# A change to a kernel

A Trainium2 kernel in raw Bass. Each change is traced through the code before it is run; then its result is given, and at the end why.

## The inputs

From the reference program:

~~~python
kernel_name = 'mk_sandwich_d1_jaxref_r8_9cdc19'
_drawn_inputs = setup_inputs
def setup_inputs(seed: int=0):
    np.random.seed(seed)
    _w = jnp.asarray
    def _L0_attn_setup():
        import jax, jax.numpy as jnp
        import numpy as np
        EPS = 1e-08
        def rms_norm(x, scale):
            d = x.shape[-1]
            norm = jnp.linalg.norm(x, ord=2, axis=-1, keepdims=True)
            rms = norm * d ** (-0.5)
            return scale * (x / (rms + EPS))
        key = jax.random.key(seed)
        ks = jax.random.split(key, 4)
        B, N, C, H = (2, 256, 128, 16)
        hd = C // H
        x = jax.random.normal(ks[0], (B, N, C), dtype=jnp.float32)
        Wqkv = jax.random.normal(ks[1], (C, 3 * C), dtype=jnp.float32) * C ** (-0.5)
        Wproj = jax.random.normal(ks[2], (C, C), dtype=jnp.float32) * C ** (-0.5)
        bproj = jnp.zeros((C,), dtype=jnp.float32)
        q_scale = jnp.ones((hd,), dtype=jnp.float32)
        k_scale = jnp.ones((hd,), dtype=jnp.float32)
        return {'x': x, 'Wqkv': Wqkv, 'Wproj': Wproj, 'bproj': bproj, 'q_scale': q_scale, 'k_scale': k_scale}
    _L0_attn_in = _L0_attn_setup()
    def _L0_ffn_setup():
        import jax, jax.numpy as jnp
        import numpy as np
        E, K = (8, 2)
        DM, DE = (128, 352)
        B, S = (1, 256)
        EPS = 1e-06
        def _rmsnorm(x, w):
            var = jnp.mean(jnp.square(x), axis=-1, keepdims=True)
            return x * jax.lax.rsqrt(var + EPS) * w
        key = jax.random.key(seed)
        kx, kg, k1, k2, k3 = jax.random.split(key, 5)
        def kaiming_uniform(k, shape, fan_in):
            bound = 1.0 / np.sqrt(fan_in)
            return jax.random.uniform(k, shape, jnp.float32, -bound, bound)
        return {'x': jax.random.normal(kx, (B, S, DM), jnp.float32), 'gate_w': kaiming_uniform(kg, (E, DM), DM), 'rms_w': jnp.ones((DM,), jnp.float32), 'W1': kaiming_uniform(k1, (E, DE, DM), DE * DM), 'W2': kaiming_uniform(k2, (E, DE, DM), DE * DM), 'W3': kaiming_uniform(k3, (E, DM, DE), DM * DE)}
    _L0_ffn_in = _L0_ffn_setup()
    _d = {'L0_attn_x': _L0_attn_in['x'], 'L0_attn_Wqkv': _L0_attn_in['Wqkv'], 'L0_attn_Wproj': _L0_attn_in['Wproj'], 'L0_attn_bproj': _L0_attn_in['bproj'], 'L0_attn_q_scale': _L0_attn_in['q_scale'], 'L0_attn_k_scale': _L0_attn_in['k_scale'], 'L0_ffn_gate_w': _L0_ffn_in['gate_w'], 'L0_ffn_rms_w': _L0_ffn_in['rms_w'], 'L0_ffn_W1': _L0_ffn_in['W1'], 'L0_ffn_W2': _L0_ffn_in['W2'], 'L0_ffn_W3': _L0_ffn_in['W3']}
    _x0 = _d['L0_attn_x']
    _d['L0_attn_x'] = jax.random.normal(jax.random.fold_in(jax.random.key(seed), 1), (4, 512, 128), dtype=_x0.dtype)
    del _x0
    return _d
def setup_inputs(seed=0):
    import zlib
    import numpy as np
    out = dict(_drawn_inputs(seed))
    spreads = {'L0_attn_bproj': (0.0, 0.1),
     'L0_attn_q_scale': (1.0, 0.2),
     'L0_attn_k_scale': (1.0, 0.2),
     'L0_ffn_rms_w': (1.0, 0.6)}
    factors = {'L0_ffn_gate_w': 47.621, 'L0_ffn_W1': 44.297, 'L0_ffn_W2': 43.579, 'L0_ffn_W3': 43.438}
    for name, (base, spread) in spreads.items():
        noise = np.random.default_rng([zlib.crc32(name.encode()), seed]).standard_normal(out[name].shape)
        drawn = base * np.exp(spread * noise) if base else spread * noise
        out[name] = jnp.asarray(drawn.astype(out[name].dtype))
    for name, factor in factors.items():
        out[name] = (out[name] * factor).astype(out[name].dtype)
    return out
~~~

## The kernel

This version passes the check below. Parts that the changes do not touch are left out, as marked.

~~~python
import concourse.bass as bass
from concourse import mybir
from contextlib import ExitStack
F32 = mybir.dt.float32
F16 = mybir.dt.float16
U32 = mybir.dt.uint32
ALU = mybir.AluOpType
ACT = mybir.ActivationFunctionType
AX = mybir.AxisListType
P = 128
B, N, C = 4, 512, 128
T = N // P
H, HD = 16, 8
G = H // 4
E, DE = 8, 352
PARTS = [(0, 128), (128, 128), (256, 96)]
TILES = E * len(PARTS)
UNITS = G * T
SLOTS = TILES
SAFE = 80.0
MAGIC = 0x5F3759DF
LN_EPS, QK_EPS, FFN_EPS = 1e-5, 1e-8, 1e-6
SPAN = 16
def slot_of(unit):
    return unit * SPAN // UNITS
UNITS_OF = [[u for u in range(UNITS) if slot_of(u) == s] for s in range(SLOTS)]
GROUP_END = {slot_of(T * (g + 1)): g for g in range(G)}
GROUP_NORM = {s + 1: g for s, g in GROUP_END.items()}
MISC = {0: ["logits"], 5: ["xT"], 6: ["qkv0", "qkv1"], 7: ["qkv2", "qkv3"],
        SPAN + 1: ["aT"], SPAN + 2: ["proj"], SPAN + 3: ["stack0"], SPAN + 4: ["stack1", "stack2"],
        SPAN + 5: ["stack3"], SPAN + 7: ["yT"]}
for s, g in GROUP_NORM.items():
    MISC[s] = [f"oT{g}"] + MISC.get(s, [])
PREP_LN, PREP_XN, PREP_SQUARES, PREP_GUESS, PREP_ROOT, PREP_INV, PREP_NORM, PREP_LOW = (
    2, 4, 8, 9, 10, 11, 14, 15)
PREP_V = [SPAN + 1, SPAN + 2]
POST_Z, POST_X1, POST_MOMENTS, POST_V, POST_Y = (SPAN + n for n in (2, 3, 4, 5, 6))
TOP2, RESIDUAL, ROUTE = 2, 0, 4
SPLIT = [5, 7]
def final_slots(att):
    return (0, 0, 1) if att is not None else (1, 1, 3)
WARM_FOR_X, WARM_FOR_QK, WARM_FOR_PROBS, WARM_FOR_Y = 4, 1, 1, 4
LAG = 2
CUT = 2
PREP_USES = ["xT", "qkv0", "qkv1", "qkv2", "qkv3"]
STACKS = [f"stack{t}" for t in range(T)]
ALL_USES = [name for slot in sorted(MISC) for name in MISC[slot] if name not in STACKS]
POST_USES = [name for name in ALL_USES if name not in PREP_USES]
N_PREP, N_ALL = len(PREP_USES), len(ALL_USES)
assert ALL_USES[0] == "logits"
START_DVE = (1, 3)
CREDIT = 4
def upto(n):
    return n + CREDIT
def spread(ap, axis, n):
    shape = list(ap.shape)
    shape[axis] = n
    return ap.broadcast_to(shape)
class Uses:
    def __init__(self, b, prep):
        self.b, self.alone = b, b is None
        self.base = 0 if b is None else b * N_ALL + N_PREP - 1
        self.names = PREP_USES if b is None else ALL_USES if prep else POST_USES
    def __getitem__(self, name):
        if isinstance(self.b, int) and self.b == B:
            return self.base - N_PREP + self.names.index(name)
        return self.base + self.names.index(name)
class Steps:
    def __init__(self, eng, sem, b, per, done=0):
        self.eng, self.sem, self.b, self.per, self.n = eng, sem, b, per, done
    def do(self, instruction):
        self.n += 1
        assert self.n <= self.per
        instruction.then_inc(self.sem, 1)
    def wait(self):
        self.eng.wait_ge(self.sem, self.b * self.per + self.n)
def layers(nc, x, wqkv, wproj, bproj, q_scale, k_scale, gate_wT, rms_w, w1T, w2T, w3T, out):
    with ExitStack() as ctx:
        def sb(name, shape, dt=F32):
            return ctx.enter_context(nc.sbuf_tensor(name, shape, dt))
        def sem(name):
            return ctx.enter_context(nc.semaphore(name))
        stream = sb("stream", [P, B * T, C])
        wqkv_sb = sb("wqkv_sb", [P, 3 * C])
        wproj_sb = sb("wproj_sb", [P, C])
        bproj_sb = sb("bproj_sb", [P, C])
        proj_sums = sb("proj_sums", [P, 2])
        proj_means = sb("proj_means", [P, 2])
        wproj_c = sb("wproj_c", [P, C])
        bproj_c = sb("bproj_c", [P, C])
        bproj_hi = sb("bproj_hi", [P, T, C], F16)
        bproj_lo = sb("bproj_lo", [P, T, C], F16)
        share = sb("share", [P, P], F16)
        rms_sb = sb("rms_sb", [P, C])
        qs_sb = sb("qs_sb", [P, H * HD])
        ks_sb = sb("ks_sb", [P, H * HD])
        qks = sb("qks", [P, H * HD])
        w_raw = sb("w_raw", [P, 2, E * DE])
        w_hi = sb("w_hi", [P, 2, E * DE], F16)
        w_lo = sb("w_lo", [P, 2, E * DE], F16)
        w3_raw = sb("w3_raw", [P, E, len(PARTS), C])
        w3_hi = sb("w3_hi", [P, E, len(PARTS), C], F16)
        w3_lo = sb("w3_lo", [P, E, len(PARTS), C], F16)
        gw = sb("gw", [P, E])
        gw_hi = sb("gw_hi", [P, E], F16)
        gw_lo = sb("gw_lo", [P, E], F16)
        ident = sb("ident", [P, P])
        ident16 = sb("ident16", [P, P], F16)
        expert_no = sb("expert_no", [P, E])
        half = sb("half", [P, 1])
        magic = sb("magic", [P, T * 2 * H], U32)
        neg_half = sb("neg_half", [P, T])
        qks_neg = sb("qks_neg", [P, H * HD])
        qks_abs = sb("qks_abs", [P, H * HD])
        qks_max = sb("qks_max", [P, 1])
        shift0 = sb("shift0", [P, 1])
        shift = sb("shift", [P, 1])
        held_dve = sb("held_dve", [P, 1])
        warm = sb("warm", [P, 1])
        held_pool = sb("held_pool", [P, T])
        stats = sb("stats", [P, T, 6])
        moments = sb("moments", [P, T, 2])
        var_eps = sb("var_eps", [P, T])
        rstd = sb("rstd", [P, T])
        xn = sb("xn", [P, T, C])
        xnT = sb("xnT", [P, N])
        qkv = sb("qkv", [P, T, 3 * C])
        squares = sb("squares", [P, T, 2 * C])
        ssq = sb("ssq", [P, T * 2 * H])
        msq = sb("msq", [P, T * 2 * H])
        guess = sb("guess", [P, 2, T * 2 * H], U32)
        newton = sb("newton", [P, 5, T * 2 * H])
        rms = sb("rms", [P, T * 2 * H])
        rms_eps = sb("rms_eps", [P, T * 2 * H])
        inv = sb("inv", [P, T * 2 * H])
        qn = sb("qn", [P, T * H, HD])
        kn = sb("kn", [P, T, H * HD])
        kw = sb("kw", [P, T * H, HD])
        stack = sb("stack", [P, 2, T * H, 2, 2, HD], F16)
        qkT = sb("qkT", [P, 2 * G, N], F16)
        v_ext = sb("v_ext", [P, T * H, 32])
        PR = 8
        probs = sb("probs", [P, PR, N])
        oT = sb("oT", [P, N])
        recip = sb("recip", [P, T, 4])
        attn = sb("attn", [P, T, C])
        attnT = sb("attnT", [P, N])
        p_stats = sb("p_stats", [P, T, 6])
        p_moments = sb("p_moments", [P, T, 2])
        p_var = sb("p_var", [P, T])
        p_rstd = sb("p_rstd", [P, T])
        xin = sb("xin", [P, T, C])
        y_var = sb("y_var", [P, T])
        y_rstd = sb("y_rstd", [P, T])
        yv = sb("yv", [P, T, C])
        y_split = sb("y_split", [P, 2, T, C], F16)
        yT = sb("yT", [P, B, 2 * N], F16)
        logit = sb("logit", [P, T, E])
        top = sb("top", [P, T, E])
        top_at = sb("top_at", [P, T, E], U32)
        top_no = sb("top_no", [P, T, 2])
        gap = sb("gap", [P, T])
        e2 = sb("e2", [P, T])
        e_sum = sb("e_sum", [P, T])
        e_inv = sb("e_inv", [P, T])
        w_top = sb("w_top", [P, 2, T])
        w_a = sb("w_a", [P, T, E])
        w_b = sb("w_b", [P, T, E])
        route = sb("route", [P, T * E])
        th = sb("th", [P, 2, N])
        act2 = sb("act2", [P, 2, N])
        HR = 4
        hid = sb("hid", [P, HR, N])
        hid_hi = sb("hid_hi", [P, HR, N], F16)
        hid_lo = sb("hid_lo", [P, HR, N], F16)
        acc = sb("acc", [P, T, C])
        f_stats = sb("f_stats", [P, T, 6])
        f_moments = sb("f_moments", [P, T, 2])
        f_var = sb("f_var", [P, T])
        f_rstd = sb("f_rstd", [P, T])
        fn = sb("fn", [P, T, C])
        result = sb("result", [P, T, C])
        def banks_of(name, n):
            return ctx.enter_context(nc.psum_tensor(name, [P, n, N], F32))
        groups = [banks_of("bank01", 2), banks_of("bank2", 1), banks_of("bank34", 2)] + [
            banks_of(f"bank{i}", 1) for i in (5, 6, 7)]
        bank = [group[:, i, :] for group in groups for i in range(group.shape[1])]
        o_bank, misc = bank[2], bank[7]
        def score_banks(ffn):
            return bank[0:2] if ffn is not None else bank[0:2] + bank[3:5]
        up_banks = bank[3:5]
        def gate_banks(att):
            return bank[5:6] if att is not None else [bank[5], bank[0]]
        def down_banks(att):
            return bank[6:7] if att is not None else [bank[6], bank[1]]
        s_wqkv = sem("wqkv_in")
        s_x0, s_x, s_small, s_attn_w, s_ffn_w, s_w3 = (
            sem(n) for n in ("x0_in", "x_in", "small_in", "attn_w_in", "ffn_w_in", "w3_in"))
        s_id0, s_ident, s_ident16, s_const, s_vzero = (
            sem(n) for n in ("ident_zero", "ident", "ident16", "constants", "v_zero"))
        s_c = sem("constant_steps")
        s_split, s_w3_split, s_centred = sem("weights_split"), sem("w3_split"), sem("projection_centred")
        s_full, s_free = sem("misc_full"), sem("misc_free")
        s_qkt_full, s_qkt_free = sem("qkT_full"), sem("qkT_free")
        s_prep = sem("prep_steps")
        s_var, s_rstd = sem("prep_var"), sem("prep_rstd")
        s_xn, s_msq, s_rms = sem("xn_ready"), sem("msq_ready"), sem("rms_ready")
        s_qkn, s_high = sem("qk_normed"), sem("high_parts")
        s_stack, s_v = sem("stack_ready"), sem("v_ready")
        s_qk, s_exp, s_pv, s_o, s_attn = (
            sem(n) for n in ("scores_done", "probs_done", "pv_done", "o_copied", "attn_steps"))
        s_post, s_pvar, s_prstd, s_y = (
            sem(n) for n in ("post_steps", "post_var", "post_rstd", "y_ready"))
        s_gap, s_e2 = sem("gap_ready"), sem("e2_ready")
        s_up, s_gate, s_tanh, s_act, s_hid, s_dn, s_comb = (
            sem(n) for n in ("up_done", "gate_done", "tanh_done", "act_done", "hid_done", "down_done", "combined"))
        s_route, s_yv, s_yrstd, s_yhigh = sem("route_steps"), sem("yv_ready"), sem("y_rstd"), sem("y_high")
        s_hi_dve, s_hi_act, s_lo = sem("hid_high_dve"), sem("hid_high_act"), sem("hid_low")
        s_fin, s_fvar, s_frstd, s_result, s_out = (
            sem(n) for n in ("final_steps", "final_var", "final_rstd", "result_ready", "out_written"))
        block = ctx.enter_context(nc.Block())
        def misc_bank(name, att):
            if name in STACKS:
                t = int(name[-1])
                return bank[4 + t] if att is None else bank[t % 2]
            if att is None and name.startswith("qkv"):
                return bank[int(name[-1])]
            return misc
        def uses_of(att, prep, slots):
            return Uses(B, True) if att is None else Uses(att, prep is not None)
        def high_on_dve(k, att):
            return att is not None and k < SPAN
        def wait_for_high(eng, b, k, att):
            if high_on_dve(k, att):
                eng.wait_ge(s_hi_dve, b * SPAN + k + 1)
            else:
                eng.wait_ge(s_hi_act, b * (TILES - SPAN) + (k if att is None else k - SPAN) + 1)
        def wanted(name, att, ffn, prep):
            stage = ffn if name == "logits" else prep if name in PREP_USES + STACKS else att
            return stage is not None
        def early_and_late(s, att, ffn, prep):
            names = [n for n in MISC.get(s, ()) if wanted(n, att, ffn, prep)]
            n_late = 1 if names and (ffn is None or names[-1][0] not in "oy") else 0
            return names[:len(names) - n_late], names[len(names) - n_late:]
        def tile_of(ap, b, t):
            if isinstance(b, int):
                return ap[:, b * T + t, :]
            return ap[:, bass.ds(b * T + t, 1), :].rearrange("p a c -> p (a c)")
        def batch_of(ap, b):
            if isinstance(b, int):
                return ap[:, b, :]
            return ap[:, bass.ds(b, 1), :].rearrange("p a n -> p (a n)")
        def some(b):
            return not isinstance(b, int) or b > 0
        def iterations(start, run, eng):
            start()
            run(0, None, 1, None, range(SLOTS))
            run(1, 0, 2, None, range(CUT))
            with eng.Fori(1, B - 1) as b:
                run(b, b - 1, b + 1, None, range(CUT, SLOTS))
                run(b + 1, b, None, b - 1, range(CUT))
            run(B - 1, B - 2, None, None, range(CUT, SLOTS))
            run(None, B - 1, None, B - 2, range(SLOTS))
# ... lines 264 to 280 left out
            def store(b):
                sp.wait_ge(s_result, upto(b + 1))
                dst = out[b] if isinstance(b, int) else out[bass.ds(b, 1)].rearrange("a n c -> (a n) c")
                sp.dma_start(dst.rearrange("(t p) c -> p t c", p=P), result[:, :, :]).then_inc(s_out, 16)
            def run(att, ffn, prep, end, slots):
                if end is not None:
                    store(end)
# ... lines 288 to 291 left out
        def _(pool):
# ... lines 293 to 307 left out
            def norm_power(b, ready, done, src, dst, n, of):
                pool.wait_ge(ready, b * of + n + 1)
                pool.tensor_tensor(dst[:, :], src[:, :], neg_half[:, :], ALU.pow).then_inc(done, 1)
            def prep_v(b, uses, tiles):
                if some(b):
                    pool.wait_ge(s_pv, b * UNITS)
                pool.wait_ge(s_free, uses["qkv3"] + 1)
                held = held_pool[:, tiles[0]:tiles[0] + 1]
                pool.tensor_tensor(held, half[:, 0:1], half[:, 0:1], ALU.mult)
                for t in tiles:
                    ins = pool.tensor_copy(v_ext[:, t * H:(t + 1) * H, 0:HD],
                                           qkv[:, t, 2 * C:3 * C].rearrange("p (h c) -> p h c", c=HD))
                if T - 1 in tiles:
                    ins.then_inc(s_v, 1)
            def hidden_low(b, k, att):
                rows = PARTS[k % len(PARTS)][1]
                wait_for_high(pool, b, k, att)
                pool.tensor_tensor(hid_lo[0:rows, k % HR, :], hid[0:rows, k % HR, :],
                                   hid_hi[0:rows, k % HR, :], ALU.subtract).then_inc(s_lo, 1)
            def post_z(b):
                norm_power(b, s_pvar, s_prstd, p_var, p_rstd, 0, 2)
            def post_x1(b):
                pool.wait_ge(s_pvar, b * 2 + 2)
                pool.tensor_tensor(y_rstd[:, :], y_var[:, :], neg_half[:, :], ALU.pow).then_inc(s_yrstd, 1)
                norm_power(b, s_pvar, s_prstd, p_var, p_rstd, 1, 2)
            def split_w3():
                pool.wait_ge(s_w3, 48)
                parts = ((slice(0, P), slice(0, 2)), (slice(0, PARTS[2][1]), slice(2, 3)))
                for rows, part in parts:
                    pool.tensor_copy(w3_hi[rows, :, part, :], w3_raw[rows, :, part, :]).then_inc(s_w3_split, 1)
                for n, (rows, part) in enumerate(parts):
                    pool.wait_ge(s_w3_split, 2)
                    pool.tensor_tensor(w3_lo[rows, :, part, :], w3_raw[rows, :, part, :],
                                       w3_hi[rows, :, part, :], ALU.subtract).then_inc(s_w3_split, 1)
            def start():
                norm_power(0, s_var, s_rstd, var_eps, rstd, 0, 1)
                prep_v(0, Uses(None, True), range(T))
# ... lines 345 to 367 left out
        def _(pe):
            pe.wait_ge(s_ident, 1)
            def keep_warm(rounds, dst):
                with pe.Fori(0, rounds):
                    for _ in range(8):
                        pe.transpose(dst[:, 0:P], ident[:, :], ident[:, :])
# ... lines 374 to 376 left out
            def fill(uses, name):
                n = uses[name]
                if uses.alone:
                    n = min(n, 1)
                if not isinstance(n, int) or n > 0:
                    pe.wait_ge(s_free, n)
            def transposes(dst, src, what):
                for t in range(T):
                    ins = pe.transpose(dst[:, t * P:(t + 1) * P], src(t), what[:, :])
                return ins
            def misc_use(name, uses, att, prep, y_ffn=None):
                misc = misc_bank(name, att)
                misc16 = misc[:, :].bitcast(F16)
                if name == "xT":
                    pe.wait_ge(s_xn, prep + 1)
                    fill(uses, name)
# ... lines 393 to 429 left out
                elif name == "yT":
                    pe.wait_ge(s_y, att + 1)
                    fill(uses, name)
                    for s in range(2):
                        for t in range(T):
                            at = s * N + t * P
                            ins = pe.transpose(misc16[:, at:at + P], y_split[:, s, t, :], ident16[:, :])
                elif name == "logits":
                    fill(uses, name)
                    for t in range(T):
# ... lines 440 to 444 left out
            def scores(b, u, pair, banks):
                g, m = divmod(u, T)
                for j in (2 * pair, 2 * pair + 1):
                    n = 4 * u + j
                    if n >= len(banks):
                        pe.wait_ge(s_exp, b * 4 * UNITS + n - len(banks) + 1)
                    elif some(b):
                        pe.wait_ge(s_exp, b * 4 * UNITS)
                    r = slice(32 * j, 32 * j + 32)
                    pe.matmul(banks[n % len(banks)][:, :], qkT[r, G + g, m * P:(m + 1) * P], qkT[r, g, :],
                              start=True, stop=True).then_inc(s_qk, 1)
            def weighted(b, u):
                g, m = divmod(u, T)
                pe.wait_ge(s_exp, b * 4 * UNITS + 4 * u + 4)
                if u == 0:
                    pe.wait_ge(s_v, b + 1)
                if m == 0 and (g > 0 or some(b)):
                    pe.wait_ge(s_o, b * G + g)
                for j in range(4):
                    ins = pe.matmul(o_bank[32 * j:32 * j + 32, :], v_ext[:, m * H + 4 * g + j, :],
                                    probs[:, (4 * u + j) % PR, :], start=m == 0, stop=m == T - 1,
                                    skip_group_check=True)
                ins.then_inc(s_pv, 1)
            def expand(b, k, which, y_b, banks):
                e, i = divmod(k, len(PARTS))
                at, rows = e * DE + PARTS[i][0], PARTS[i][1]
                dst, done, used = banks[k % len(banks)], (s_up, s_gate)[which], (s_act, s_hid)[which]
                before = k + 1 - len(banks) if which == 0 else max(k + 1 - len(banks), 0)
                pe.wait_ge(used, upto(b * TILES + before))
                hi, lo = (w[:, which, at:at + rows] for w in (w_hi, w_lo))
                pe.matmul(dst[0:rows, :], hi, y_b[:, 0:N], start=True, stop=False)
                pe.matmul(dst[0:rows, :], hi, y_b[:, N:2 * N], start=False, stop=False)
                pe.matmul(dst[0:rows, :], lo, y_b[:, 0:N], start=False, stop=True).then_inc(done, 1)
# ... lines 478 to 490 left out
            def start():
                for name in PREP_USES + STACKS:
                    misc_use(name, Uses(None, True), None, 0)
                keep_warm(WARM_FOR_QK, bank[2])
            def run(att, ffn, prep, end, slots):
# ... lines 496 to 502 left out
                for s in slots:
# ... lines 504 to 507 left out
                    if ffn is not None:
                        if s == 0:
                            pe.wait_ge(s_free, uses["logits"])
                        expand(ffn, s, 0, y_ffn, up_banks)
                    if ffn is None and late == ["yT"]:
# ... lines 513 to 546 left out
        def _(act):
# ... lines 548 to 550 left out
            def copy_out(uses, name, dst, src):
                act.wait_ge(s_full, uses[name] + 1)
                act.activation(dst, src, ACT.Copy).then_inc(s_free, 1)
            def misc_use(name, uses, att, prep):
                misc = misc_bank(name, att)
                misc16 = misc[:, :].bitcast(F16)
                if name == "xT":
                    copy_out(uses, name, xnT[:, :], misc[:, :])
                elif name.startswith("qkv"):
                    if name == "qkv0" and some(prep):
                        act.wait_ge(s_v, prep)
                    t = int(name[3:])
# ... lines 563 to 572 left out
            def high_parts(b):
                for n, (dst, src) in enumerate(((stack[:, 0, :, 0, :, :], qn), (stack[:, 1, :, :, 0, :], kw))):
                    act.wait_ge(s_qkn, 2 * b + n + 1)
                    act.activation(dst, spread(src[:, :, :].rearrange("p n (a c) -> p n a c", a=1), 2, 2),
                                   ACT.Copy).then_inc(s_high, 1)
            def o_copy(b, g, uses):
                act.wait_ge(s_pv, b * UNITS + (g + 1) * T)
                if g > 0:
                    act.wait_ge(s_full, uses[f"oT{g - 1}"] + 1)
                act.activation(oT[:, :], o_bank[:, :], ACT.Copy).then_inc(s_o, 1)
# ... lines 583 to 600 left out
            def tanh(b, k):
                rows = PARTS[k % len(PARTS)][1]
                act.wait_ge(s_up, b * TILES + k + 1)
                act.wait_ge(s_act, upto(b * TILES + k - 1))
                act.activation(th[0:rows, k % 2, :], up_banks[k % 2][0:rows, :], ACT.Tanh, scale=0.5).then_inc(s_tanh, 1)
            def hidden_high(b, k, att):
                if high_on_dve(k, att):
                    return
                rows = PARTS[k % len(PARTS)][1]
                act.wait_ge(s_hid, upto(b * TILES + k + 1))
                act.wait_ge(s_dn, upto(b * TILES + k + 1 - HR))
                act.activation(hid_hi[0:rows, k % HR, :], hid[0:rows, k % HR, :], ACT.Copy).then_inc(s_hi_act, 1)
            def y_high(b):
                act.wait_ge(s_yrstd, b + 1)
                act.wait_ge(s_yv, b + 1)
                for t in range(T):
                    ins = act.activation(y_split[:, 0, t, :], yv[:, t, :], ACT.Copy, scale=y_rstd[:, t:t + 1])
                ins.then_inc(s_yhigh, 1)
            def start():
                for name in PREP_USES + STACKS:
                    if name == "stack0":
                        high_parts(0)
                    if name not in [f"stack{t}" for t in START_DVE]:
                        misc_use(name, Uses(None, True), None, 0)
# ... lines 625 to 659 left out
        def _(dve):
# ... lines 661 to 693 left out
            def split_weights(n):
                if n == 0:
                    dve.wait_ge(s_ffn_w, 48)
                    c.do(v.tensor_copy(gw_hi[:, :], gw[:, :]))
                    c.wait()
                    c.do(v.tensor_tensor(gw_lo[:, :], gw[:, :], gw_hi[:, :], ALU.subtract))
                v.tensor_copy(w_hi[:, n, :], w_raw[:, n, :]).then_inc(s_split, 1)
                dve.wait_ge(s_split, 2 * n + 1)
                v.tensor_tensor(w_lo[:, n, :], w_raw[:, n, :], w_hi[:, n, :], ALU.subtract).then_inc(s_split, 1)
            def moments_of(st, src, s_mom, mom, var, ready, both=None):
                for t in range(T):
                    st.do(v.bn_stats(s_mom[:, t, :], src(t)))
                st.wait()
                st.do(v.tensor_copy(held_dve[:, :], half[:, 0:1]))
                for t in range(T):
                    st.do(v.bn_aggr(mom[:, t, :], s_mom[:, t, :]))
                st.wait()
                if both is not None:
                    st.do(v.tensor_scalar(both[:, :], mom[:, :, 1], 1.0 + FFN_EPS, LN_EPS * FFN_EPS,
                                          ALU.mult, ALU.add))
                v.tensor_scalar(var[:, :], mom[:, :, 1], LN_EPS, None, ALU.add).then_inc(ready, 1)
            def normalised(st, dst, src, mom, r):
                for t in range(T):
                    st.do(v.tensor_scalar(dst(t), src(t), mom[:, t, 0:1], r[:, t:t + 1],
                                          ALU.subtract, ALU.mult))
            def prep_ln(b):
                st = Steps(dve, s_prep, b, PREP_STEPS)
                dve.wait_ge(s_x if some(b) else s_x0, 16)
                moments_of(st, lambda t: tile_of(stream, b, t), stats, moments, var_eps, s_var)
                return st
            def prep_xn(b, st):
                dve.wait_ge(s_rstd, b + 1)
                for t in range(T):
                    ins = v.tensor_scalar(xn[:, t, :], tile_of(stream, b, t), moments[:, t, 0:1],
                                          rstd[:, t:t + 1], ALU.subtract, ALU.mult)
                    if t < T - 1:
                        st.do(ins)
                st.wait()
                ins.then_inc(s_xn, 1)
            def prep_squares(b, st, uses):
                def square(t):
                    st.do(v.tensor_tensor(squares[:, t, :], qkv[:, t, 0:2 * C], qkv[:, t, 0:2 * C], ALU.mult))
                def by_head(t):
                    st.do(v.reduce_sum(ssq[:, t * 2 * H:(t + 1) * 2 * H],
                                       squares[:, t, :].rearrange("p (h c) -> p h c", c=HD), AX.X))
# ... lines 739 to 744 left out
                else:
                    dve.wait_ge(s_free, uses["qkv3"] + 1)
                    for t in range(T):
                        square(t)
# ... lines 749 to 752 left out
            def prep_guess(b, st):
                st.do(v.tensor_scalar(msq[:, :], ssq[:, :], 1.0 / HD, None, ALU.mult))
                st.wait()
                st.do(v.tensor_scalar(guess[:, 0, :], msq[:, :].bitcast(U32), 1, 0xFFFFFFFF,
                                      ALU.logical_shift_right, ALU.bitwise_xor))
                st.wait()
                st.do(v.tensor_copy(held_dve[:, :], half[:, 0:1]))
                st.do(v.tensor_tensor(guess[:, 1, :], guess[:, 0, :], magic[:, :], ALU.add))
                st.wait()
            def prep_root(b, st, n):
                root = newton[:, 1 + n, :] if n else guess[:, 1, :].bitcast(F32)
                st.do(v.tensor_tensor(newton[:, 0, :], msq[:, :], root, ALU.mult))
                st.wait()
                st.do(v.scalar_tensor_tensor(out=newton[:, 1, :], in0=newton[:, 0, :], scalar=-0.5,
                                             in1=root, op0=ALU.mult, op1=ALU.mult))
                st.wait()
                st.do(v.scalar_tensor_tensor(out=newton[:, 2 + n, :], in0=newton[:, 1, :], scalar=1.5,
                                             in1=root, op0=ALU.add, op1=ALU.mult))
                st.wait()
            def prep_inv(b, st):
                st.do(v.tensor_tensor(rms[:, :], msq[:, :], newton[:, 4, :], ALU.mult))
                st.wait()
                st.do(v.tensor_scalar(rms_eps[:, :], rms[:, :], QK_EPS, None, ALU.add))
                st.wait()
                st.do(v.reciprocal(inv[:, :], rms_eps[:, :]))
                st.wait()
            def prep_norm(b, st):
                by_head = inv[:, :].rearrange("p (t h a) -> p t h a", t=T, a=1)
                def by_rms(dst, first, h0):
                    return v.tensor_tensor(
                        dst, qkv[:, :, first:first + C].rearrange("p t (h c) -> p t h c", c=HD),
                        spread(by_head[:, :, h0:h0 + H, :], 3, HD), ALU.mult)
                by_rms(qn[:, :, :].rearrange("p (t h) c -> p t h c", t=T), 0, 0).then_inc(s_qkn, 1)
                st.do(by_rms(kn[:, :, :].rearrange("p t (h c) -> p t h c", c=HD), C, H))
                st.wait()
                v.tensor_tensor(kw[:, :, :].rearrange("p (t h) c -> p t (h c)", t=T), kn[:, :, :],
                                spread(qks[:, :].rearrange("p (a n) -> p a n", a=1), 1, T),
                                ALU.mult).then_inc(s_qkn, 1)
            def prep_low(b, st):
                dve.wait_ge(s_high, 2 * b + 1)
                q2 = spread(qn[:, :, :].rearrange("p n (a c) -> p n a c", a=1), 2, 2)
                k2 = spread(kw[:, :, :].rearrange("p n (a c) -> p n a c", a=1), 2, 2)
                q_hi, q_lo = stack[:, 0, :, 0, :, :], stack[:, 0, :, 1, :, :]
                k_hi, k_lo = stack[:, 1, :, :, 0, :], stack[:, 1, :, :, 1, :]
                st.do(v.tensor_tensor(q_lo, q2, q_hi, ALU.subtract))
                dve.wait_ge(s_high, 2 * b + 2)
                v.tensor_tensor(k_lo, k2, k_hi, ALU.subtract).then_inc(s_stack, 1)
                assert st.n == PREP_STEPS, st.n
            PREP_STEPS = (2 * T + 1) + (T - 1) + 2 * T + 4 + 3 * 3 + 3 + 1 + 1
            def o_norm(b, g, uses):
                dve.wait_ge(s_full, uses[f"oT{g}"] + 1)
                view = misc[:, :].rearrange("p (t j c) -> p t j c", t=T, c=32)
                v.reciprocal(recip[:, :, :], view[:, :, :, HD]).then_inc(s_attn, 1)
                dve.wait_ge(s_attn, b * G + g + 1)
                v.tensor_tensor(attn[:, :, 32 * g:32 * g + 32].rearrange("p t (j c) -> p t j c", c=HD),
                                view[:, :, :, 0:HD],
                                spread(recip[:, :, :].rearrange("p t (j a) -> p t j a", a=1), 3, HD),
                                ALU.mult).then_inc(s_free, 1)
            POST_STEPS = 2 * (2 * T + 1) + (T - 1) + 2
            TOP2_STEPS = 1 + T
            ROUTE_STEPS = TOP2_STEPS + 1 + T + 1 + 4 + 2 * T + 1
            def post_z(b, uses):
                st = Steps(dve, s_post, b, POST_STEPS)
                dve.wait_ge(s_full, uses["proj"] + 1)
                moments_of(st, lambda t: misc[:, t * C:(t + 1) * C], p_stats, p_moments, p_var, s_pvar)
                return st
            def post_x1(b, st):
                dve.wait_ge(s_prstd, 2 * b + 1)
                for t in range(T):
                    ins = v.scalar_tensor_tensor(out=tile_of(stream, b, t), in0=misc[:, t * C:(t + 1) * C],
                                                 scalar=p_rstd[:, t:t + 1], in1=tile_of(stream, b, t),
                                                 op0=ALU.mult, op1=ALU.add)
                    if t < T - 1:
                        st.do(ins)
                ins.then_inc(s_free, 1)
            def post_moments(b, st, uses):
                dve.wait_ge(s_free, uses["proj"] + 1)
                st.do(v.tensor_copy(held_dve[:, :], half[:, 0:1]))
                moments_of(st, lambda t: tile_of(stream, b, t), p_stats, p_moments, p_var, s_pvar, y_var)
            def post_v(b, st):
                for t in range(T):
                    ins = v.scalar_tensor_tensor(out=yv[:, t, :], in0=tile_of(stream, b, t),
                                                 scalar=p_moments[:, t, 0:1], in1=rms_sb[:, :],
                                                 op0=ALU.subtract, op1=ALU.mult)
                ins.then_inc(s_yv, 1)
            def post_y(b, st):
                dve.wait_ge(s_yhigh, b + 1)
                for t in range(T):
                    ins = v.scalar_tensor_tensor(out=y_split[:, 1, t, :], in0=yv[:, t, :],
                                                 scalar=y_rstd[:, t:t + 1], in1=y_split[:, 0, t, :],
                                                 op0=ALU.mult, op1=ALU.subtract)
                ins.then_inc(s_y, 1)
                assert st.n == POST_STEPS, st.n
            def top_2(b, uses):
                st = Steps(dve, s_route, b, ROUTE_STEPS)
                dve.wait_ge(s_full, uses["logits"] + 1)
                v.tensor_copy(logit[:, :, :], misc[:, 0:T * E].rearrange("p (t e) -> p t e", t=T)
                              ).then_inc(s_free, 1)
                dve.wait_ge(s_free, uses["logits"] + 1)
                st.do(v.tensor_copy(held_dve[:, :], half[:, 0:1]))
                for t in range(T):
                    st.do(v.max(top[:, t, :], logit[:, t, :]))
                st.wait()
                v.tensor_tensor(gap[:, :], top[:, :, 1], top[:, :, 0], ALU.subtract).then_inc(s_gap, 1)
                assert st.n == TOP2_STEPS
            def residual(b):
                dve.wait_ge(s_prstd, 2 * b + 2)
                for t in range(T):
                    v.tensor_scalar(xin[:, t, :], tile_of(stream, b, t), p_moments[:, t, 0:1],
                                    p_rstd[:, t:t + 1], ALU.subtract, ALU.mult)
# ... lines 863 to 916 left out
            FIN_STEPS = 3 * T + 1
            def final(b):
                dve.wait_ge(s_comb, upto((b + 1) * E))
                st = Steps(dve, s_fin, b, FIN_STEPS)
                moments_of(st, lambda t: acc[:, t, :], f_stats, f_moments, f_var, s_fvar)
            def final_add(b):
                st = Steps(dve, s_fin, b, FIN_STEPS, 2 * T + 1)
                dve.wait_ge(s_frstd, b + 1)
                normalised(st, lambda t: fn[:, t, :], lambda t: acc[:, t, :], f_moments, f_rstd)
                dve.wait_ge(s_out, upto(16 * b))
                st.wait()
                for t in range(T):
                    ins = v.tensor_tensor(result[:, t, :], fn[:, t, :], tile_of(stream, b, t), ALU.add)
                ins.then_inc(s_result, 1)
                assert st.n == FIN_STEPS
# ... lines 932 to 1011 left out
def kernel(L0_attn_x, L0_attn_Wqkv, L0_attn_Wproj, L0_attn_bproj, L0_attn_q_scale, L0_attn_k_scale,
# ... lines 1013 to 1016 left out
    def rows(a, repeat=1):
        return np.ascontiguousarray(np.broadcast_to(np.tile(np.asarray(a), repeat), (P, a.shape[0] * repeat)))
# ... lines 1019 to 1032 left out
    args = [nc.dram_tensor(f"in_{name}", a.shape, mybir.dt.from_np(a.dtype), kind="ExternalInput").ap()
            for name, a in arrays.items()]
    out = nc.dram_tensor("out_dram", (B, N, C), F32, kind="ExternalOutput").ap()
# ... lines 1036 to 1039 left out
~~~

## The check

Each version is built for the chip and then run in the instruction-level simulator with its race detector on. The run must end, and the outputs must be finite and agree with the reference within bounds. A version can fail by a data race, a semaphore race, a deadlock, NaN or inf, wrong values, a read of memory that it has not written, or a refusal by the build. The simulator fills memory that was never written with NaN and refuses most reads of bytes that still belong to an earlier tile.

## Change 1, to the kernel above

~~~diff
--- before.py
+++ after.py
@@ -26,13 +26,13 @@
 UNITS_OF = [[u for u in range(UNITS) if slot_of(u) == s] for s in range(SLOTS)]
 GROUP_END = {slot_of(T * (g + 1)): g for g in range(G)}
 GROUP_NORM = {s + 1: g for s, g in GROUP_END.items()}
-MISC = {0: ["logits"], 5: ["xT"], 6: ["qkv0", "qkv1"], 7: ["qkv2", "qkv3"],
+MISC = {0: ["logits"], 6: ["xT", "qkv0"], 7: ["qkv1", "qkv2"], 8: ["qkv3"], 99: ["qkv2", "qkv3"],
         SPAN + 1: ["aT"], SPAN + 2: ["proj"], SPAN + 3: ["stack0"], SPAN + 4: ["stack1", "stack2"],
         SPAN + 5: ["stack3"], SPAN + 7: ["yT"]}
 for s, g in GROUP_NORM.items():
     MISC[s] = [f"oT{g}"] + MISC.get(s, [])
 PREP_LN, PREP_XN, PREP_SQUARES, PREP_GUESS, PREP_ROOT, PREP_INV, PREP_NORM, PREP_LOW = (
-    2, 4, 8, 9, 10, 11, 14, 15)
+    3, 5, 8, 9, 10, 11, 14, 15)
 PREP_V = [SPAN + 1, SPAN + 2]
 POST_Z, POST_X1, POST_MOMENTS, POST_V, POST_Y = (SPAN + n for n in (2, 3, 4, 5, 6))
 TOP2, RESIDUAL, ROUTE = 2, 0, 4
~~~

### Trace

1. Hunk 1 moves "xT" from slot 5 to 6, "qkv1" to 7 and "qkv3" to 8. It adds key 99 with ["qkv2", "qkv3"]. It touches `MISC`, `ALL_USES`, `POST_USES`, `N_ALL`, the thresholds on `s_full` and `s_free`, and `misc` (bank 7).
Hunk 2 moves `PREP_LN` from 2 to 3 and `PREP_XN` from 4 to 5. It touches `s_prep`, `s_var`, `s_rstd`, `s_xn` and `xn`. `PREP_SQUARES` stays 8.

2. Constants: T=4, G=4, UNITS=16, SLOTS=TILES=24, SPAN=16, so `slot_of(u)`=u. `GROUP_END`={4:0, 8:1, 12:2, 16:3} and `GROUP_NORM`={5:0, 9:1, 13:2, 17:3}.

3. Old `ALL_USES`: logits, oT0, xT, qkv0 to qkv3, oT1, oT2, oT3, aT, proj, yT, so `N_ALL`=13. New, over `sorted(MISC)`: logits 0, oT0 1, xT 2, qkv0 3, qkv1 4, qkv2 5, qkv3 6, oT1 7, oT2 8, oT3 9, aT 10, proj 11, yT 12, then slot 99 adds qkv2 13 and qkv3 14. `N_ALL`=15. `names.index` returns the first match, so indices within one batch are unchanged. `POST_USES` drops the prep names and keeps 8 entries. `ALL_USES[0] == "logits"` still holds.

4. Is slot 99 ever executed? `iterations` passes only `range(SLOTS)`, `range(CUT)` and `range(CUT, SLOTS)`, and `early_and_late` reads `MISC.get(s, ())` for those s. The largest s is 23. A batch still performs 13 uses at most, while `self.base = b * N_ALL + N_PREP - 1` now steps by 15.

5. The bodies of `run`, parts of `start` and `misc_use`, and the initial credits are left out; the counts below use the printed increments and the constants of the passing code.

6. Counting `s_free` in the passing code. `start` performs the five `PREP_USES`, giving indices 0 to 4. For batch 0, base = 4, and "logits" is not wanted since ffn is None. So oT0 is 5, and `fill` waits `s_free` >= 5, matching five earlier frees. Twelve uses follow, indices 5 to 16 (yT = 4+12), leaving the count at 17. Batch 1's old base is 13+4 = 17, which agrees exactly, so stacks add nothing to this count and there is no spare credit of 2.

7. The same count after the change. Batch 0 has base 4 and identical indices, so `run(0, None, 1, None, range(SLOTS))` ends with `s_free` and `s_full` at 17. Batch 1 has base 15+4 = 19. In `run(1, 0, 2, None, range(CUT))`, slot 0, PE's `misc_use("logits")` calls `fill`, which does `pe.wait_ge(s_free, n)` with n = 19. PE's `run` also has `pe.wait_ge(s_free, uses["logits"])` before `expand` when `s == 0`, the same 19.

8. Can anything raise `s_free` from 17 to 19? The printed increments are in `copy_out`, `o_norm`, `post_x1` and `top_2`. `top_2` waits `s_full >= uses["logits"] + 1` = 20. `o_norm` for batch 1 waits `s_full >= 19+1+1` = 21. `copy_out` of xT waits 22, and `post_x1` follows `post_z`, which waits 19+11+1 = 31. `s_full` follows PE's fills, and PE is stopped at slot 0. No increment can come; PE waits for ever, DVE stops at `top_2`, and ACT stops at `tanh`, waiting `s_up` >= 1. Later trips would be short by 4 (b=2: 34 against 30) and 6 (b=3: 49 against 43) but are never reached.

9. Does batch 0 fail earlier? `PREP_XN`=5 comes before xT at slot 6. `prep_xn` waits `s_rstd >= b+1` after `prep_ln` at slot 3, and PE waits `pe.wait_ge(s_xn, prep + 1)` before transposing `xn`. That order is kept by semaphores.

10. Slot 8 now holds both qkv3 and `prep_squares`, which waits `s_free >= uses["qkv3"] + 1` = 11. With ffn None, `early_and_late` makes qkv3 late in slot 8. PE's fill needs `s_free` >= 10, which ACT's copy of qkv2 in slot 7 supplies. ACT's copy of qkv3 then gives 11. A cycle would need PE or ACT to wait in slot 8 on DVE work placed after `prep_squares`; DVE's next free is `o_norm` of oT1 in slot 9, which waits `s_full` >= 12. The printed lines show no cycle, and one in the unseen lines would also be a hang.

11. Bank 7 is still handed over one use at a time in the same order, through `fill` and the increments of `s_free`, with unchanged indices within one batch. No operand, shape or allocation changes, and the step asserts do not depend on slots.

12. Batch 0 keeps its numbering and its guarded accesses, so no race is found ahead of the stall. The wait for `s_free` >= 19 with only 17 increments available holds on every schedule, at slot 0 of batch 1. The version is expected to build and then deadlock there.

Verdict before the run: it deadlocks (chance of passing: 2 in 100).

### Result

The version deadlocked.

~~~text
DeadlockException: Deadlock detected!
simulate(): machine quiescent with 6 timeline(s) still parked — deadlock:
  Core 0: PE waits for ACT, ACT waits for PE.
  The program has branches, so an instruction said to be still to come may never run.
  Core 0: PE is stuck at I-823 (EventSemaphore, just before kernel.py:475): misc_free (Sem117) is 17 and must be >= 19. ACT I-3657 (Activation, kernel.py:553) would add 1, but comes 88 instructions after I-3481, where ACT is stuck; 21 more instructions would add to it.
  Core 0: ACT is stuck at I-3481 (EventSemaphore, just before kernel.py:605): up_done (Sem141) is 0 and must be >= 1. PE I-826 (Matmult, kernel.py:477) would add 1, but comes 3 instructions after I-823, where PE is stuck; 71 more instructions would add to it.
  Core 0: SP is stuck at I-6247 (FusedRegOps, just before kernel.py:284): result_ready (Sem158) is 4 and must be >= 5. DVE I-5574 (TensorTensor, kernel.py:929) would add 1, but comes 402 instructions after I-4814, where DVE is stuck; 2 more instructions would add to it.
  Core 0: PL is stuck at I-139 (TensorTensor, kernel.py:325): hid_high_dve (Sem152) is 0 and must be >= 1. DVE I-4822 (TensorCopy, kernel.py:902) would add 1, but comes 5 instructions after I-4814, where DVE is stuck; 31 more instructions would add to it.
  Core 0: DVE is stuck at I-4814 (EventSemaphore, just before kernel.py:891): tanh_done (Sem143) is 0 and must be >= 1. ACT I-3482 (Activation, kernel.py:605) would add 1, but comes 1 instruction after I-3481, where ACT is stuck; 71 more instructions would add to it.
~~~

## Trying a fix

Steps 3, 7 and 8 found this fault. Key 99 makes `N_ALL` 15 while a batch performs 13 uses, so batch 1's "logits" asks `misc_free` for 19 against 17. A repair must remove the unexecuted names from the count; dropping the key also corrects every later batch.

~~~diff
--- before.py
+++ after.py
@@ -27,5 +27,5 @@
 GROUP_END = {slot_of(T * (g + 1)): g for g in range(G)}
 GROUP_NORM = {s + 1: g for s, g in GROUP_END.items()}
-MISC = {0: ["logits"], 6: ["xT", "qkv0"], 7: ["qkv1", "qkv2"], 8: ["qkv3"], 99: ["qkv2", "qkv3"],
+MISC = {0: ["logits"], 6: ["xT", "qkv0"], 7: ["qkv1", "qkv2"], 8: ["qkv3"],
         SPAN + 1: ["aT"], SPAN + 2: ["proj"], SPAN + 3: ["stack0"], SPAN + 4: ["stack1", "stack2"],
         SPAN + 5: ["stack3"], SPAN + 7: ["yT"]}
~~~

`N_ALL` returns to 13, so batch 1 starts at base 17 and each later base matches the uses performed. The moved uses and the later `PREP_LN` and `PREP_XN` stay. The risk is slot 8, where `prep_squares` now needs "qkv3" freed in the same slot, beside expert work that batch 0 never ran. The printed waits of PE and ACT there reach back to slot 7 or to earlier steps of slot 8, so a cycle is unlikely, though the slot bodies are left out. Chance of passing: 86 in 100.

The patched version passed the check.

The run confirms that `N_ALL` = 13 was what batch 1 onwards needed, and that every batch completes with "xT" to "qkv3" in slots 6 to 8 and `PREP_LN`, `PREP_XN` at 3 and 5; it was not run on a chip. The patch cures the fault and adds no wait. It gives up only key 99, whose uses no slot ran. The forecast's view of slot 8 rested partly on left-out bodies.

## Why change 1 failed

The rule comes from the code: `Uses` sets `base = b * N_ALL + N_PREP - 1`, so `N_ALL` must equal the number of `misc` uses that one full batch really performs. Before the change every key of `MISC` was a slot below `SLOTS`, so the two agreed. A chip would hang too: the Trainium skill, "Debugging Trainium Hangs", lists unsatisfiable semaphore waits as a cause of hangs.

The trace in hindsight. Steps 3, 4 and 7 decided it. Step 8 is false in "DVE stops at `top_2`": `TOP2` is 2, and DVE stops earlier, at I-4814, waiting for `tanh_done` >= 1; that placement rested on the left-out `run`. ACT's stop at `tanh` was right. Step 7 gives two PE waits for 19 and names the one in `fill` first. The message places PE just before line 475, the first matmul of `expand`, so PE stops at the wait in `run` and does not reach `fill` for "logits". Step 6 inferred, with `misc_use` partly left out, that stacks and credits add nothing; the value 17 confirms it. Step 10's doubt about a cycle in slot 8 is settled in the simulator for all batches: the patched version keeps those slots and ran to the end.

To carry over. When a schedule table such as `MISC` is edited and a per-batch semaphore stride such as `N_ALL` is derived from it, count the table's entries against the slots the loops really visit. Then compare the second batch's first threshold with all the increments delivered before it, here 5 from `start` and 12 from batch 0.
